# Layers 2 and 3 of the top MLP reworked: layer 2 puts batch rows on partitions, and the final dot product moves from TensorE to VectorE

A Trainium2 kernel in raw Bass, reviewed for correctness before it was run.

## The reference

~~~python
import numpy as np
import jax
import jax.numpy as jnp
def _softmax(x, axis=-1):
    return jax.nn.softmax(x, axis=axis)
def _gelu(x):
    return jax.nn.gelu(x, approximate=True)
def _silu(x):
    return jax.nn.silu(x)
def _sigmoid(x):
    return jax.nn.sigmoid(x)
def _layernorm(x, axis=-1, eps=1e-05):
    m = jnp.mean(x, axis=axis, keepdims=True)
    v = jnp.var(x, axis=axis, keepdims=True)
    return (x - m) / jnp.sqrt(v + eps)
def _scatter_add(tgt, idx, src, axis=0):
    return tgt.at[idx].add(src)
def _segment_sum(src, seg, n):
    return jax.ops.segment_sum(src, seg, n)
kernel_name = 'mk_dlrm_tower_d1_rec_r8_9862b5'
def setup_inputs(seed: int=0):
    np.random.seed(seed)
    _w = jnp.asarray
    def _rec_inputs():
        import jax
        import jax.numpy as jnp
        _tk = jax.random.key(seed)
        dense_ctx = jax.random.normal(jax.random.fold_in(_tk, 190), (2048, 16), jnp.float32)
        ids = jnp.stack([jax.random.randint(jax.random.fold_in(_tk, 200 + f), (2048,), 0, v, jnp.int32) for f, v in enumerate([125000, 12500, 12500, 1250, 1000, 1000, 12500, 1000, 12500, 12500, 1250, 1000, 1250, 1000, 1250, 12500, 1000, 12500, 1000, 1250, 1250, 1000, 1000, 1000, 1250, 1000, 1000])], axis=1)
        tbl_0 = 0.05 * jax.random.normal(jax.random.fold_in(_tk, 500 + 0), (125000, 128), jnp.float32)
        tbl_1 = 0.05 * jax.random.normal(jax.random.fold_in(_tk, 500 + 1), (12500, 128), jnp.float32)
        tbl_2 = 0.05 * jax.random.normal(jax.random.fold_in(_tk, 500 + 2), (12500, 128), jnp.float32)
        tbl_3 = 0.05 * jax.random.normal(jax.random.fold_in(_tk, 500 + 3), (1250, 128), jnp.float32)
        tbl_4 = 0.05 * jax.random.normal(jax.random.fold_in(_tk, 500 + 4), (1000, 128), jnp.float32)
        tbl_5 = 0.05 * jax.random.normal(jax.random.fold_in(_tk, 500 + 5), (1000, 128), jnp.float32)
        tbl_6 = 0.05 * jax.random.normal(jax.random.fold_in(_tk, 500 + 6), (12500, 128), jnp.float32)
        tbl_7 = 0.05 * jax.random.normal(jax.random.fold_in(_tk, 500 + 7), (1000, 128), jnp.float32)
        tbl_8 = 0.05 * jax.random.normal(jax.random.fold_in(_tk, 500 + 8), (12500, 128), jnp.float32)
        tbl_9 = 0.05 * jax.random.normal(jax.random.fold_in(_tk, 500 + 9), (12500, 128), jnp.float32)
        tbl_10 = 0.05 * jax.random.normal(jax.random.fold_in(_tk, 500 + 10), (1250, 128), jnp.float32)
        tbl_11 = 0.05 * jax.random.normal(jax.random.fold_in(_tk, 500 + 11), (1000, 128), jnp.float32)
        tbl_12 = 0.05 * jax.random.normal(jax.random.fold_in(_tk, 500 + 12), (1250, 128), jnp.float32)
        tbl_13 = 0.05 * jax.random.normal(jax.random.fold_in(_tk, 500 + 13), (1000, 128), jnp.float32)
        tbl_14 = 0.05 * jax.random.normal(jax.random.fold_in(_tk, 500 + 14), (1250, 128), jnp.float32)
        tbl_15 = 0.05 * jax.random.normal(jax.random.fold_in(_tk, 500 + 15), (12500, 128), jnp.float32)
        tbl_16 = 0.05 * jax.random.normal(jax.random.fold_in(_tk, 500 + 16), (1000, 128), jnp.float32)
        tbl_17 = 0.05 * jax.random.normal(jax.random.fold_in(_tk, 500 + 17), (12500, 128), jnp.float32)
        tbl_18 = 0.05 * jax.random.normal(jax.random.fold_in(_tk, 500 + 18), (1000, 128), jnp.float32)
        tbl_19 = 0.05 * jax.random.normal(jax.random.fold_in(_tk, 500 + 19), (1250, 128), jnp.float32)
        tbl_20 = 0.05 * jax.random.normal(jax.random.fold_in(_tk, 500 + 20), (1250, 128), jnp.float32)
        tbl_21 = 0.05 * jax.random.normal(jax.random.fold_in(_tk, 500 + 21), (1000, 128), jnp.float32)
        tbl_22 = 0.05 * jax.random.normal(jax.random.fold_in(_tk, 500 + 22), (1000, 128), jnp.float32)
        tbl_23 = 0.05 * jax.random.normal(jax.random.fold_in(_tk, 500 + 23), (1000, 128), jnp.float32)
        tbl_24 = 0.05 * jax.random.normal(jax.random.fold_in(_tk, 500 + 24), (1250, 128), jnp.float32)
        tbl_25 = 0.05 * jax.random.normal(jax.random.fold_in(_tk, 500 + 25), (1000, 128), jnp.float32)
        tbl_26 = 0.05 * jax.random.normal(jax.random.fold_in(_tk, 500 + 26), (1000, 128), jnp.float32)
        _rk = jax.random.fold_in(_tk, 7)
        W_top1 = 0.0521996 * jax.random.normal(jax.random.fold_in(_tk, 801), (367, 512), jnp.float32)
        W_top2 = 0.0441942 * jax.random.normal(jax.random.fold_in(_tk, 802), (512, 256), jnp.float32)
        W_top3 = 0.0625 * jax.random.normal(jax.random.fold_in(_tk, 803), (256, 1), jnp.float32)
        b_top1 = jnp.zeros((512,), jnp.float32)
        b_top2 = jnp.zeros((256,), jnp.float32)
        return (dense_ctx, ids, tbl_0, tbl_1, tbl_2, tbl_3, tbl_4, tbl_5, tbl_6, tbl_7, tbl_8, tbl_9, tbl_10, tbl_11, tbl_12, tbl_13, tbl_14, tbl_15, tbl_16, tbl_17, tbl_18, tbl_19, tbl_20, tbl_21, tbl_22, tbl_23, tbl_24, tbl_25, tbl_26, W_top1, b_top1, W_top2, b_top2, W_top3)
    dense_ctx, ids, tbl_0, tbl_1, tbl_2, tbl_3, tbl_4, tbl_5, tbl_6, tbl_7, tbl_8, tbl_9, tbl_10, tbl_11, tbl_12, tbl_13, tbl_14, tbl_15, tbl_16, tbl_17, tbl_18, tbl_19, tbl_20, tbl_21, tbl_22, tbl_23, tbl_24, tbl_25, tbl_26, W_top1, b_top1, W_top2, b_top2, W_top3 = _rec_inputs()
    def _L0_rec_setup():
        import jax, jax.numpy as jnp
        import numpy as np
        key = jax.random.key(seed)
        B, F, D = (2048, 27, 128)
        inputs = jax.random.normal(key, (B, F, D), dtype=jnp.float32)
        return {'inputs': inputs, 'num_feas': F}
    _L0_rec_all = _L0_rec_setup()
    _L0_rec_in = {k: v for k, v in _L0_rec_all.items() if k in ()}
    del _L0_rec_all
    return {'dense_ctx': dense_ctx, 'ids': ids, 'tbl_0': tbl_0, 'tbl_1': tbl_1, 'tbl_2': tbl_2, 'tbl_3': tbl_3, 'tbl_4': tbl_4, 'tbl_5': tbl_5, 'tbl_6': tbl_6, 'tbl_7': tbl_7, 'tbl_8': tbl_8, 'tbl_9': tbl_9, 'tbl_10': tbl_10, 'tbl_11': tbl_11, 'tbl_12': tbl_12, 'tbl_13': tbl_13, 'tbl_14': tbl_14, 'tbl_15': tbl_15, 'tbl_16': tbl_16, 'tbl_17': tbl_17, 'tbl_18': tbl_18, 'tbl_19': tbl_19, 'tbl_20': tbl_20, 'tbl_21': tbl_21, 'tbl_22': tbl_22, 'tbl_23': tbl_23, 'tbl_24': tbl_24, 'tbl_25': tbl_25, 'tbl_26': tbl_26, 'W_top1': W_top1, 'b_top1': b_top1, 'W_top2': W_top2, 'b_top2': b_top2, 'W_top3': W_top3}
def reference(dense_ctx, ids, tbl_0, tbl_1, tbl_2, tbl_3, tbl_4, tbl_5, tbl_6, tbl_7, tbl_8, tbl_9, tbl_10, tbl_11, tbl_12, tbl_13, tbl_14, tbl_15, tbl_16, tbl_17, tbl_18, tbl_19, tbl_20, tbl_21, tbl_22, tbl_23, tbl_24, tbl_25, tbl_26, W_top1, b_top1, W_top2, b_top2, W_top3):
    import jax
    import jax.numpy as jnp
    def _L0_rec_ref(inputs, num_feas):
        import jax, jax.numpy as jnp
        import numpy as np
        dot_products = jnp.einsum('bnd,bmd->bnm', inputs, inputs)
        r, c = np.tril_indices(num_feas, k=-1)
        flat_interactions = dot_products[:, c, r]
        return flat_interactions
    e = jnp.stack([tbl_0[ids[:, 0]], tbl_1[ids[:, 1]], tbl_2[ids[:, 2]], tbl_3[ids[:, 3]], tbl_4[ids[:, 4]], tbl_5[ids[:, 5]], tbl_6[ids[:, 6]], tbl_7[ids[:, 7]], tbl_8[ids[:, 8]], tbl_9[ids[:, 9]], tbl_10[ids[:, 10]], tbl_11[ids[:, 11]], tbl_12[ids[:, 12]], tbl_13[ids[:, 13]], tbl_14[ids[:, 14]], tbl_15[ids[:, 15]], tbl_16[ids[:, 16]], tbl_17[ids[:, 17]], tbl_18[ids[:, 18]], tbl_19[ids[:, 19]], tbl_20[ids[:, 20]], tbl_21[ids[:, 21]], tbl_22[ids[:, 22]], tbl_23[ids[:, 23]], tbl_24[ids[:, 24]], tbl_25[ids[:, 25]], tbl_26[ids[:, 26]]], axis=1)
    z = _L0_rec_ref(e, 27)
    z = z.reshape(z.shape[0], -1)
    h = jnp.concatenate([z, dense_ctx], axis=1)
    h = jnp.maximum(h @ W_top1 + b_top1, 0.0)
    h = jnp.maximum(h @ W_top2 + b_top2, 0.0)
    y = h @ W_top3
    return y
_drawn_inputs = setup_inputs
def setup_inputs(seed=0):
    import zlib
    import numpy as np
    out = dict(_drawn_inputs(seed))
    spreads = {'b_top1': (0.0, 0.1), 'b_top2': (0.0, 0.1)}
    factors = {}
    for name, (base, spread) in spreads.items():
        noise = np.random.default_rng([zlib.crc32(name.encode()), seed]).standard_normal(out[name].shape)
        drawn = base * np.exp(spread * noise) if base else spread * noise
        out[name] = jnp.asarray(drawn.astype(out[name].dtype))
    for name, factor in factors.items():
        out[name] = (out[name] * factor).astype(out[name].dtype)
    return out
~~~

## The kernel before

This version passed the check below.

~~~python
import concourse.bass as bass
from concourse import mybir
from contextlib import ExitStack
BATCH = 2048
FEATURES = 27
TABLE_ROWS = [125000, 12500, 12500, 1250, 1000, 1000, 12500, 1000, 12500, 12500, 1250, 1000, 1250, 1000, 1250, 12500,
              1000, 12500, 1000, 1250, 1250, 1000, 1000, 1000, 1250, 1000, 1000]
DIM = 128
DENSE = 16
HIDDEN1 = 512
HIDDEN2 = 256
P = 128
N_LOOKUP = 10
LOOKUP_ROWS = min(TABLE_ROWS)
LOOKUP = [f for f in range(FEATURES) if TABLE_ROWS[f] == LOOKUP_ROWS][:N_LOOKUP]
GATHER = [f for f in range(FEATURES) if f not in LOOKUP]
PART_ROWS = 8
LOOKUP_PARTS = LOOKUP_ROWS // PART_ROWS
EVEN_PARTS = LOOKUP_PARTS // 16 * 16
TABLE_LOADS = 2 * 16
ORDER = GATHER + LOOKUP
CHUNK = 256
N_CHUNKS = BATCH // CHUNK
GROUP = 4
LANE = CHUNK // GROUP
HALVES = CHUNK // P
COLS = GROUP * FEATURES
HALF_LANE = LANE // HALVES
DIST = (FEATURES - 1) // 2
N_TILES = (9, 9, 8)
K_TILES = len(N_TILES)
PAIR_ROWS = N_TILES[0] * DIST
DENSE_ROWS = (P - PAIR_ROWS, DENSE - (P - PAIR_ROWS), 0)
K_ROWS = tuple(PAIR_ROWS + d for d in DENSE_ROWS)
SLOT_SIZES = (4, 4, 3, 3, 3)
SLOTS = [list(range(sum(SLOT_SIZES[:g]), sum(SLOT_SIZES[:g + 1]))) for g in range(len(SLOT_SIZES))]
N_GATHERS = HALVES * len(SLOTS)
T_PER_BANK = 4
N_GRAMS = LANE // T_PER_BANK
HALF_GRAMS = N_GRAMS // HALVES
GRAMS_EACH = N_GRAMS // 2
UNIT_ROWS = 2
UNITS_PER_TABLE = PART_ROWS // UNIT_ROWS
N_UNITS = N_LOOKUP * UNITS_PER_TABLE
UNIT_RING = 4
ID_PARTS = 5
TABLES_PER_PART = N_LOOKUP // ID_PARTS
UNITS_PER_PART = N_UNITS // ID_PARTS
LATE_PART = 4
LOOKUP_BANKS = 2
GATHER_BANKS = 2
STAGES = 4
TABLES_AHEAD = 2
LAYERS = ("split", "layer1", "layer2", "layer3")
EARLY_UNITS = 24
GRAMS_FROM, GRAMS_TO = 0.08, 0.94
LAYERS_AT = (0.40, 0.62, 0.78, 0.90)
def merged(*timed):
    return [event for at, event in sorted((pair for events in timed for pair in events), key=lambda pair: pair[0])]
def spread(events, first=0.0, end=1.0, offset=0.5):
    return [(first + (end - first) * (n + offset) / len(events), event) for n, event in enumerate(events)]
def grams_of(c, h):
    return [("gram", c, h * HALF_GRAMS + b) for b in range(HALF_GRAMS)]
def gathers_of(c, h):
    return [("gather", c, h * len(SLOTS) + g) for g in range(len(SLOTS))]
def first_order():
    return merged(spread([("unit", 0, u) for u in range(N_UNITS)]), spread(gathers_of(0, 0), 0.05, 0.75))
def half_order(c, h):
    if h == 1:
        return merged(spread([("unit", c + 1, u) for u in range(EARLY_UNITS)]), spread(gathers_of(c, 1), offset=0.6),
                      spread(grams_of(c, 0), GRAMS_FROM, GRAMS_TO))
    events = [spread([("unit", c, u) for u in range(EARLY_UNITS, N_UNITS)]), spread(gathers_of(c, 0), offset=0.6),
              spread(grams_of(c - 1, 1), GRAMS_FROM, GRAMS_TO)]
    if c > 1:
        events.append([(at, (layer, c - 2, None)) for at, layer in zip(LAYERS_AT, LAYERS)])
    return merged(*events)
def last_order():
    c = N_CHUNKS - 1
    order = merged(spread(gathers_of(c, 1), offset=0.9), spread(grams_of(c, 0), 0.0, 0.4),
                   spread([(layer, c - 1, None) for layer in LAYERS], 0.4, 0.8))
    order += grams_of(c, 1)
    return order + [(layer, c, None) for layer in LAYERS]
def dlrm_tower(nc, dense_t, ids, lookup_ids, tables, w1, b1, w2, b2, w3, y_out):
    fp32, fp32r, i32 = mybir.dt.float32, mybir.dt.float32r, mybir.dt.int32
    ALU, ACT = mybir.AluOpType, mybir.ActivationFunctionType
    o1_tiles, o2_tiles = HIDDEN1 // P, HIDDEN2 // P
    LAYER_BANKS = 2
    TILES_PER_BANK = o1_tiles // LAYER_BANKS
    with ExitStack() as ctx:
        def sbuf(name, shape, dt=fp32):
            return ctx.enter_context(nc.sbuf_tensor(name, shape, dt))
        def psum(name):
            return ctx.enter_context(nc.psum_tensor(name, [P, 512], fp32))
        def semaphore(name):
            return ctx.enter_context(nc.semaphore(name))
        x_dram = nc.dram_tensor("gram_dram", [2, FEATURES, FEATURES, GROUP, LANE], fp32, kind="Internal").ap()
        identity = sbuf("identity", [P, P])
        index = [sbuf(f"index{p}", [P, HALVES, FEATURES], i32) for p in range(2)]
        rows = [sbuf(f"rows{g}", [P, len(SLOTS[g]) * DIM]) for g in range(len(SLOTS))]
        table_hi = sbuf("table_hi", [LOOKUP_PARTS, N_LOOKUP, PART_ROWS, DIM], fp32r)
        table_lo = sbuf("table_lo", [LOOKUP_PARTS, N_LOOKUP, PART_ROWS, DIM], fp32r)
        row_number_int = sbuf("row_number_int", [P, PART_ROWS], i32)
        row_number = sbuf("row_number", [P, PART_ROWS])
        ids_all = [sbuf(f"ids_all{part}", [P, TABLES_PER_PART, CHUNK], i32) for part in range(ID_PARTS)]
        one_hot = [sbuf(f"one_hot{i}", [LOOKUP_PARTS, UNIT_ROWS, CHUNK], fp32r) for i in range(UNIT_RING)]
        emb = [sbuf(f"emb{p}", [P, LANE, FEATURES, GROUP]) for p in range(2)]
        gram = [sbuf(f"gram{h}", [COLS, FEATURES, GROUP, HALF_LANE]) for h in range(HALVES)]
        z = sbuf("z", [P, K_TILES, CHUNK])
        z_hi = sbuf("z_hi", [P, K_TILES, CHUNK], fp32r)
        z_lo = sbuf("z_lo", [P, K_TILES, CHUNK], fp32r)
        w1_hi = sbuf("w1_hi", [P, K_TILES, HIDDEN1], fp32r)
        w1_lo = sbuf("w1_lo", [P, K_TILES, HIDDEN1], fp32r)
        STAGE_COLS = STAGES * PART_ROWS * DIM
        w1_flat = emb[1][:, :, :, :].rearrange("p t f s -> p (t f s)")[:, STAGE_COLS:STAGE_COLS + K_TILES * HIDDEN1]
        w1_sb = w1_flat.rearrange("p (k o) -> p k o", k=K_TILES)
        w2_sb = sbuf("w2_sb", [P, o1_tiles, HIDDEN2])
        w3_sb = sbuf("w3_sb", [P, o2_tiles])
        b1_sb = sbuf("b1_sb", [P, o1_tiles])
        b2_sb = sbuf("b2_sb", [P, o2_tiles])
        h1_rest = sbuf("h1_rest", [P, o1_tiles - K_TILES, CHUNK])
        h1 = [z[:, k, :] for k in range(K_TILES)] + [h1_rest[:, k, :] for k in range(o1_tiles - K_TILES)]
        h2_first = sbuf("h2_first", [P, CHUNK])
        h2 = [h2_first[:, :], h1[0]]
        y_sb = h1_rest[0:1, 0, :]
        gather_ps = [psum(f"gather_ps{i}") for i in range(GATHER_BANKS)]
        lookup_ps = [psum(f"lookup_ps{i}")[:, 0:CHUNK] for i in range(LOOKUP_BANKS)]
        gram_ps = [psum(f"gram_ps{i}") for i in range(2)]
        layer_ps = [psum(f"layer_ps{i}") for i in range(LAYER_BANKS)]
        w1_in = semaphore("w1_in")
        weights_in = semaphore("weights_in")
        ident_zero = semaphore("ident_zero")
        consts_ready = semaphore("consts_ready")
        row_number_ready = semaphore("row_number_ready")
        stage_in = [semaphore(f"stage_in{i}") for i in range(STAGES)]
        table_hi_ready = semaphore("table_hi_ready")
        table_lo_ready = semaphore("table_lo_ready")
        index_ready = [semaphore(f"index_ready{p}") for p in range(2)]
        rows_in = [semaphore(f"rows_in{g}") for g in range(len(SLOTS))]
        transposed = semaphore("transposed")
        gather_out = semaphore("gather_out")
        ids_ready = [semaphore(f"ids_ready{part}") for part in range(ID_PARTS)]
        unit_ready = semaphore("unit_ready")
        unit_free = semaphore("unit_free")
        lookup_out = semaphore("lookup_out")
        gram_full = semaphore("gram_full")
        gram_out_act = semaphore("gram_out_act")
        gram_out_dve = semaphore("gram_out_dve")
        x_written = [semaphore(f"x_written{h}") for h in range(HALVES)]
        z_ready = semaphore("z_ready")
        z_cleared = semaphore("z_cleared")
        z_hi_ready = semaphore("z_hi_ready")
        z_split = semaphore("z_split")
        w1_hi_ready = semaphore("w1_hi_ready")
        w1_split = semaphore("w1_split")
        l1_full = semaphore("l1_full")
        h1_ready = semaphore("h1_ready")
        l2_full = semaphore("l2_full")
        h2_ready = semaphore("h2_ready")
        l3_full = semaphore("l3_full")
        y_ready = semaphore("y_ready")
        y_stored = semaphore("y_stored")
        sp_passed = semaphore("sp_passed")
        pool_passed = semaphore("pool_passed")
        act_passed = semaphore("act_passed")
        ROWS_FREE = len(SLOTS)
        GATHER_FREE = GATHER_BANKS
        LOOKUP_FREE = LOOKUP_BANKS
        GRAM_FREE = 1
        DMA_FREE = 16
        L1_FREE = LAYER_BANKS
        L3_FREE = 1
        W1_EVEN = PAIR_ROWS // 16 * 16 - 16
        W1_LOADS = 2 * 16 * K_TILES
        WEIGHT_LOADS = 16 * 4
        X_WRITES = 16 * GROUP
        Z_READS = 16 * (K_TILES + 3)
        def settle(engine):
            passed = {nc.sync: sp_passed, nc.gpsimd: pool_passed, nc.scalar: act_passed}
            engine.sem_inc(passed[engine], 1)
        def copy_grams(copy, b, done):
            src = gram_ps[b % 2][0:COLS, 0:T_PER_BANK * COLS].rearrange("m (t n s) -> m n s t", s=GROUP, n=FEATURES)
            h, t = b // HALF_GRAMS, b % HALF_GRAMS * T_PER_BANK
            copy(gram[h][:, :, :, t:t + T_PER_BANK], src).then_inc(done, 1)
        def stage(i):
            flat = emb[1][:, :, :, :].rearrange("p t f s -> p (t f s)")
            return flat[0:LOOKUP_PARTS, i * PART_ROWS * DIM:(i + 1) * PART_ROWS * DIM]
        first_steps = half_order(0, 1) + half_order(1, 0)
        loop_steps = [event for c in (1, 2) for event in half_order(c, 1) + half_order(c + 1, 0)]
        block = ctx.enter_context(nc.Block())
        @block.sync
        def _(sp):
            for h in range(HALVES):
                sp.sem_inc(x_written[h], DMA_FREE)
            sp.sem_inc(z_ready, DMA_FREE)
            def load_index(c, p):
                sp.dma_start(index[p][:, :, :].rearrange("p h f -> p (h f)"), ids[bass.ds(c * P, P), :]).then_inc(index_ready[p], 16)
            def load_ids(c, part):
                src = lookup_ids[bass.ds(c, 1), part, :].rearrange("c b -> (c b)")
                sp.dma_start(ids_all[part][:, :, :].rearrange("p k b -> p (k b)"), src.partition_broadcast(P)
                             ).then_inc(ids_ready[part], 16)
            def load_table(k):
                src = tables[LOOKUP[k]].rearrange("(p r) d -> p (r d)", r=PART_ROWS)
                for part in (slice(0, EVEN_PARTS), slice(EVEN_PARTS, LOOKUP_PARTS)):
                    sp.dma_start(stage(k % STAGES)[part, :], src[part, :]).then_inc(stage_in[k % STAGES], 16)
            def prefetch_ids(c, part):
                sp.wait_ge(unit_ready, (c - 1) * N_UNITS + (part + 1) * UNITS_PER_PART)
                settle(sp)
                load_ids(c, part)
            def prefetch_index(c, p):
                sp.wait_ge(transposed, (c - 1) * N_GATHERS + ROWS_FREE)
                settle(sp)
                load_index(c, p)
            def load_dense(c):
                sp.wait_ge(l3_full, c + L3_FREE)
                settle(sp)
                sp.dma_start(z[PAIR_ROWS:K_ROWS[0], 0, :],
                             dense_t[0:DENSE_ROWS[0], bass.ds(c * CHUNK, CHUNK)]).then_inc(z_ready, 16)
                sp.dma_start(z[PAIR_ROWS:K_ROWS[1], 1, :],
                             dense_t[DENSE_ROWS[0]:DENSE, bass.ds(c * CHUNK, CHUNK)]).then_inc(z_ready, 16)
            def store_grams(c, p, h):
                sp.wait_ge(gram_out_act, c * GRAMS_EACH + (h + 1) * GRAMS_EACH // HALVES + GRAM_FREE)
                sp.wait_ge(gram_out_dve, c * GRAMS_EACH + (h + 1) * GRAMS_EACH // HALVES + GRAM_FREE)
                settle(sp)
                t_half = slice(h * HALF_LANE, (h + 1) * HALF_LANE)
                for s in range(GROUP):
                    sp.dma_start(x_dram[p, :, :, s, t_half], gram[h][s:COLS:GROUP, :, s, :]).then_inc(x_written[h], 16)
            def load_pairs(c, p):
                for h in range(HALVES):
                    sp.wait_ge(x_written[h], (c + 1) * X_WRITES + DMA_FREE)
                settle(sp)
                diagonal, base = (FEATURES + 1) * CHUNK, p * FEATURES * FEATURES * CHUNK
                for k in range(K_TILES):
                    src = bass.AP(x_dram.tensor, base + sum(N_TILES[:k]) * diagonal + CHUNK,
                                  [[diagonal, N_TILES[k]], [CHUNK, DIST], [1, CHUNK]])
                    sp.dma_start(z[0:N_TILES[k] * DIST, k, :], src).then_inc(z_ready, 16)
                src = bass.AP(x_dram.tensor, base + (DIST + 1) * CHUNK, [[diagonal, DIST], [1, CHUNK]])
                sp.dma_start(z[N_TILES[2] * DIST:PAIR_ROWS, 2, :], src).then_inc(z_ready, 16)
            load_index(0, 0)
            load_table(0)
            load_ids(0, 0)
            load_table(1)
            k0 = 0
            for k in range(K_TILES):
                for part in (slice(0, W1_EVEN), slice(W1_EVEN, K_ROWS[k])):
                    sp.dma_start(w1_sb[part, k, :], w1[k0 + part.start:k0 + part.stop, :]).then_inc(w1_in, 16)
                k0 += K_ROWS[k]
            for k in range(2, STAGES):
                load_table(k)
                load_ids(0, k - 1)
            load_index(1, 1)
            for k in range(STAGES, N_LOOKUP):
                sp.wait_ge(table_hi_ready, k - STAGES + 1)
                sp.wait_ge(table_lo_ready, k - STAGES + 1)
                load_table(k)
                if k - 1 < ID_PARTS:
                    load_ids(0, k - 1)
            for part in range(ID_PARTS):
                prefetch_ids(1, part)
            sp.dma_start(w2_sb[:, :, :], w2.rearrange("(k p) o -> p k o", p=P)).then_inc(weights_in, 16)
            sp.dma_start(w3_sb[:, :], w3).then_inc(weights_in, 16)
            sp.dma_start(b1_sb[:, :], b1).then_inc(weights_in, 16)
            sp.dma_start(b2_sb[:, :], b2).then_inc(weights_in, 16)
            sp.wait_ge(z_cleared, 1)
            def next_chunk(c, p):
                prefetch_index(c + 2, p)
                for part in range(LATE_PART - 1):
                    prefetch_ids(c + 2, part)
                store_grams(c, p, 0)
                prefetch_ids(c + 2, LATE_PART - 1)
            def step(c, p):
                store_grams(c - 1, 1 - p, 1)
                for part in range(LATE_PART, ID_PARTS):
                    prefetch_ids(c + 1, part)
                load_dense(c - 1)
                load_pairs(c - 1, 1 - p)
                sp.wait_ge(z_ready, (c - 1) * Z_READS + DMA_FREE)
                next_chunk(c, p)
            next_chunk(0, 0)
            with sp.Fori(0, N_CHUNKS // 2 - 1) as i:
                step(i * 2 + 1, 1)
                step(i * 2 + 2, 0)
            last = N_CHUNKS - 1
            store_grams(last - 1, 0, 1)
            load_dense(last - 1)
            load_pairs(last - 1, 0)
            sp.wait_ge(z_ready, (last - 1) * Z_READS + DMA_FREE)
            for h in range(HALVES):
                store_grams(last, 1, h)
            load_dense(last)
            load_pairs(last, 1)
            for part in range(LATE_PART):
                sp.wait_ge(ids_ready[part], (N_CHUNKS + 1) * 16)
            sp.wait_ge(index_ready[N_CHUNKS % 2], (N_CHUNKS // 2 + 1) * 16)
            sp.wait_ge(y_stored, 16 * N_CHUNKS + DMA_FREE)
        @block.gpsimd
        def _(pool):
            def gathers(c, p, use):
                pool.wait_ge(index_ready[p], (use + 1) * 16)
                settle(pool)
                for k in range(N_GATHERS):
                    h, g = divmod(k, len(SLOTS))
                    pool.wait_ge(transposed, c * N_GATHERS + k + 1)
                    settle(pool)
                    for j, n in enumerate(SLOTS[g]):
                        f = ORDER[n]
                        pool.indirect_dma_start(
                            rows[g][:, j * DIM:(j + 1) * DIM], None, tables[f],
                            bass.IndirectOffsetOnAxis(index[p][:, h, f:f + 1], 0)).then_inc(rows_in[g], 16)
            nc.gpsimd.iota(row_number_int[:, :], [[1, PART_ROWS]], base=0, channel_multiplier=PART_ROWS
                           ).then_inc(consts_ready, 1)
            nc.gpsimd.memset(identity[:, :], 0.0).then_inc(ident_zero, 1)
            pool.wait_ge(ident_zero, 1)
            nc.gpsimd.affine_select(out=identity[:, :], in_=identity[:, :], compare_op=ALU.not_equal, fill=1.0,
                                    base=0, pattern=[[-1, P]], channel_multiplier=1).then_inc(consts_ready, 1)
            with pool.Fori(0, N_CHUNKS // 2) as i:
                gathers(i * 2, 0, i)
                gathers(i * 2 + 1, 1, i)
        @block.tensor
        def _(pe):
            pe.sem_inc(transposed, ROWS_FREE)
            pe.sem_inc(unit_free, UNIT_RING)
            pe.sem_inc(l1_full, L1_FREE)
            pe.sem_inc(l3_full, L3_FREE)
            def gather(c, k):
                g = k % len(SLOTS)
                pe.wait_ge(rows_in[g], (c * HALVES + k // len(SLOTS) + 1) * 16 * len(SLOTS[g]))
                pe.wait_ge(gather_out, c * N_GATHERS + k + 1)
                for j in range(len(SLOTS[g])):
                    last = nc.tensor.transpose(gather_ps[k % GATHER_BANKS][:, j * P:(j + 1) * P],
                                               rows[g][:, j * DIM:(j + 1) * DIM], identity[:, :])
                last.then_inc(transposed, 1)
            def lookup_unit(c, u):
                k, part = divmod(u, UNITS_PER_TABLE)
                if part == 0:
                    pe.wait_ge(lookup_out, c * N_LOOKUP + k + 1)
                pe.wait_ge(unit_ready, c * N_UNITS + u + 1)
                for r in range(UNIT_ROWS):
                    row = part * UNIT_ROWS + r
                    for table in (table_hi, table_lo):
                        last = nc.tensor.matmul(lookup_ps[k % LOOKUP_BANKS], table[:, k, row, :],
                                                one_hot[u % UNIT_RING][:, r, :],
                                                start=(row == 0 and table is table_hi),
                                                stop=(row == PART_ROWS - 1 and table is table_lo))
                last.then_inc(unit_free, 1)
            def gram_bank(c, p, b):
                if b % HALF_GRAMS == 0:
                    h = b // HALF_GRAMS
                    pe.wait_ge(gather_out, (c * HALVES + h + 1) * len(SLOTS) + GATHER_FREE)
                    pe.wait_ge(lookup_out, (c + 1) * N_LOOKUP + LOOKUP_FREE)
                pe.wait_ge(gram_out_dve if b % 2 else gram_out_act, c * GRAMS_EACH + b // 2 + 1)
                for t in range(T_PER_BANK):
                    group = emb[p][:, b * T_PER_BANK + t, :, :].rearrange("d f s -> d (f s)")
                    last = nc.tensor.matmul(gram_ps[b % 2][0:COLS, t * COLS:(t + 1) * COLS], group, group,
                                            start=True, stop=True)
                last.then_inc(gram_full, 1)
            def layer1(c):
                pe.wait_ge(z_split, c + 1)
                pe.wait_ge(y_ready, c + 1)
                for bank in range(LAYER_BANKS):
                    for j in range(TILES_PER_BANK):
                        o = bank * TILES_PER_BANK + j
                        halves = ((w1_hi, z_hi), (w1_hi, z_lo), (w1_lo, z_hi))
                        products = [(k, w_half, z_half) for k in range(K_TILES) for w_half, z_half in halves]
                        for n, (k, w_half, z_half) in enumerate(products):
                            last = nc.tensor.matmul(layer_ps[bank][:, j * CHUNK:(j + 1) * CHUNK],
                                                    w_half[0:K_ROWS[k], k, o * P:(o + 1) * P],
                                                    z_half[0:K_ROWS[k], k, :],
                                                    start=(n == 0), stop=(n == len(products) - 1))
                    last.then_inc(l1_full, 1)
            def layer2(c):
                for o in range(o2_tiles):
                    for k in range(o1_tiles):
                        if o == 0 and k % TILES_PER_BANK == 0:
                            pe.wait_ge(h1_ready, c * LAYER_BANKS + k // TILES_PER_BANK + 1)
                        last = nc.tensor.matmul(layer_ps[o][:, 0:CHUNK], w2_sb[:, k, o * P:(o + 1) * P], h1[k],
                                                start=(k == 0), stop=(k == o1_tiles - 1))
                    last.then_inc(l2_full, 1)
            def layer3(c):
                for k in range(o2_tiles):
                    pe.wait_ge(h2_ready, c * o2_tiles + k + 1)
                    last = nc.tensor.matmul(layer_ps[0][0:1, 0:CHUNK], w3_sb[:, k:k + 1], h2[k],
                                            start=(k == 0), stop=(k == o2_tiles - 1))
                last.then_inc(l3_full, 1)
            def run(c0, p0, order):
                for what, c, k in order:
                    if what == "gram":
                        gram_bank(c0 + c, (p0 + c) % 2, k)
                    elif what == "gather":
                        gather(c0 + c, k)
                    elif what == "unit":
                        lookup_unit(c0 + c, k)
                    elif what == "layer1":
                        layer1(c0 + c)
                    elif what == "layer2":
                        layer2(c0 + c)
                    elif what == "layer3":
                        layer3(c0 + c)
            pe.wait_ge(consts_ready, 2)
            for what, c, k in first_order():
                if what == "gather":
                    gather(c, k)
                else:
                    if c == 0 and k % UNITS_PER_TABLE == 0:
                        pe.wait_ge(table_hi_ready, k // UNITS_PER_TABLE + 1)
                        pe.wait_ge(table_lo_ready, k // UNITS_PER_TABLE + 1)
                    lookup_unit(c, k)
            run(0, 0, first_steps)
            pe.wait_ge(weights_in, WEIGHT_LOADS)
            pe.wait_ge(w1_split, 1)
            with pe.Fori(0, N_CHUNKS // 2 - 1) as i:
                run(i * 2, 0, loop_steps)
            run(0, 0, last_order())
        @block.scalar
        def _(act):
            act.sem_inc(gather_out, GATHER_FREE)
            act.sem_inc(lookup_out, LOOKUP_FREE)
            act.sem_inc(gram_out_act, GRAM_FREE)
            act.sem_inc(y_ready, 1)
            act.sem_inc(y_stored, DMA_FREE)
            def copy_gather(c, p, k):
                h, g = divmod(k, len(SLOTS))
                n0, n = SLOTS[g][0], len(SLOTS[g])
                act.wait_ge(transposed, c * N_GATHERS + k + 1 + ROWS_FREE)
                dst = emb[p][:, h * HALF_LANE:(h + 1) * HALF_LANE, n0:n0 + n, :].rearrange("d t f s -> d f t s")
                src = gather_ps[k % GATHER_BANKS][:, 0:n * P].rearrange("d (f t s) -> d f t s", f=n, s=GROUP)
                nc.scalar.activation(dst, src, ACT.Copy).then_inc(gather_out, 1)
            def copy_lookup(c, p, k):
                act.wait_ge(unit_free, c * N_UNITS + (k + 1) * UNITS_PER_TABLE + UNIT_RING)
                src = lookup_ps[k % LOOKUP_BANKS].rearrange("d (t s) -> d t s", s=GROUP)
                nc.scalar.activation(emb[p][:, :, len(GATHER) + k, :], src, ACT.Copy).then_inc(lookup_out, 1)
            def relu1(c):
                act.wait_ge(y_stored, c * 16 + DMA_FREE)
                for bank in range(LAYER_BANKS):
                    act.wait_ge(l1_full, c * LAYER_BANKS + bank + 1 + L1_FREE)
                    for j in range(TILES_PER_BANK):
                        o = bank * TILES_PER_BANK + j
                        last = nc.scalar.activation(h1[o], layer_ps[bank][:, j * CHUNK:(j + 1) * CHUNK],
                                                    ACT.Relu, bias=b1_sb[:, o:o + 1])
                    last.then_inc(h1_ready, 1)
            def relu2(c):
                for o in range(o2_tiles):
                    act.wait_ge(l2_full, c * o2_tiles + o + 1)
                    nc.scalar.activation(h2[o], layer_ps[o][:, 0:CHUNK], ACT.Relu, bias=b2_sb[:, o:o + 1]
                                         ).then_inc(h2_ready, 1)
            def copy_y(c):
                act.wait_ge(l3_full, c + 1 + L3_FREE)
                nc.scalar.activation(y_sb, layer_ps[0][0:1, 0:CHUNK], ACT.Copy).then_inc(y_ready, 1)
                act.wait_ge(y_ready, c + 2)
                settle(act)
                act.dma_start(y_out[bass.ds(c * CHUNK, CHUNK), :].rearrange("b o -> o b"),
                              y_sb).then_inc(y_stored, 16)
            def run(c0, p0, order):
                for what, c, k in order:
                    if what == "gram":
                        if k % HALF_GRAMS == 0 and c > 0:
                            act.wait_ge(x_written[k // HALF_GRAMS], (c0 + c) * X_WRITES + DMA_FREE)
                        if k % 2 == 0:
                            act.wait_ge(gram_full, (c0 + c) * N_GRAMS + k + 1)
                            copy_grams(nc.scalar.copy, k, gram_out_act)
                    elif what == "gather":
                        copy_gather(c0 + c, (p0 + c) % 2, k)
                    elif what == "unit":
                        if k % UNITS_PER_TABLE == UNITS_PER_TABLE - 1:
                            copy_lookup(c0 + c, (p0 + c) % 2, k // UNITS_PER_TABLE)
                    elif what == "layer1":
                        relu1(c0 + c)
                    elif what == "layer2":
                        relu2(c0 + c)
                    elif what == "layer3":
                        copy_y(c0 + c)
            def table_high(k):
                act.wait_ge(stage_in[k % STAGES], (k // STAGES + 1) * TABLE_LOADS)
                nc.scalar.activation(table_hi[:, k, :, :].rearrange("p r d -> p (r d)"), stage(k % STAGES), ACT.Copy
                                     ).then_inc(table_hi_ready, 1)
            for n in range(TABLES_AHEAD):
                table_high(n)
            act.wait_ge(w1_in, W1_LOADS)
            for k in range(K_TILES):
                last = nc.scalar.activation(w1_hi[0:K_ROWS[k], k, :], w1_sb[0:K_ROWS[k], k, :], ACT.Copy)
            last.then_inc(w1_hi_ready, 1)
            for what, c, k in first_order():
                table, part = divmod(k, UNITS_PER_TABLE)
                if what == "gather":
                    copy_gather(c, c, k)
                elif part == UNITS_PER_TABLE - 1:
                    if table + TABLES_AHEAD < N_LOOKUP:
                        table_high(table + TABLES_AHEAD)
                    copy_lookup(c, c, table)
            act.wait_ge(table_lo_ready, N_LOOKUP)
            act.wait_ge(w1_split, 1)
            run(0, 0, first_steps)
            act.wait_ge(weights_in, WEIGHT_LOADS)
            with act.Fori(0, N_CHUNKS // 2 - 1) as i:
                run(i * 2, 0, loop_steps)
            run(0, 0, last_order())
        @block.vector
        def _(dve):
            dve.sem_inc(gram_out_dve, GRAM_FREE)
            def make_unit(c, u):
                k, part = divmod(u, UNITS_PER_TABLE)
                if u % UNITS_PER_PART == 0:
                    dve.wait_ge(ids_ready[u // UNITS_PER_PART], (c + 1) * 16)
                dve.wait_ge(unit_free, c * N_UNITS + u + 1)
                table_ids = ids_all[u // UNITS_PER_PART][0:LOOKUP_PARTS, k % TABLES_PER_PART, :]
                for r in range(UNIT_ROWS):
                    row = part * UNIT_ROWS + r
                    last = nc.vector.tensor_scalar(one_hot[u % UNIT_RING][:, r, :], table_ids,
                                                   row_number[0:LOOKUP_PARTS, row:row + 1], None, ALU.is_equal)
                last.then_inc(unit_ready, 1)
            def table_low(k):
                dve.wait_ge(table_hi_ready, k + 1)
                nc.vector.tensor_tensor(table_lo[:, k, :, :].rearrange("p r d -> p (r d)"), stage(k % STAGES),
                                        table_hi[:, k, :, :].rearrange("p r d -> p (r d)").bitcast(fp32),
                                        ALU.subtract).then_inc(table_lo_ready, 1)
            def split_z(c):
                dve.wait_ge(z_ready, (c + 1) * Z_READS + DMA_FREE)
                dve.wait_ge(l1_full, c * LAYER_BANKS + L1_FREE)
                nc.vector.tensor_copy(z_hi[:, :, :], z[:, :, :]).then_inc(z_hi_ready, 1)
                dve.wait_ge(z_hi_ready, c + 1)
                nc.vector.tensor_tensor(z_lo[:, :, :], z[:, :, :], z_hi[:, :, :].bitcast(fp32), ALU.subtract
                                        ).then_inc(z_split, 1)
            def run(c0, order, end=None):
                for what, c, k in order:
                    if what == "gram":
                        if k % HALF_GRAMS == 0 and c > 0:
                            dve.wait_ge(x_written[k // HALF_GRAMS], (c0 + c) * X_WRITES + DMA_FREE)
                        if k % 2 == 1:
                            dve.wait_ge(gram_full, (c0 + c) * N_GRAMS + k + 1)
                            copy_grams(nc.vector.tensor_copy, k, gram_out_dve)
                    elif what == "unit":
                        ahead, u = divmod(k + UNIT_RING, N_UNITS)
                        if end is None or (c + ahead) * N_UNITS + u < end:
                            make_unit(c0 + c + ahead, u)
                    elif what == "split":
                        split_z(c0 + c)
            nc.vector.memset(z[:, :, :], 0.0).then_inc(z_cleared, 1)
            dve.wait_ge(consts_ready, 1)
            nc.vector.tensor_copy(row_number[:, :], row_number_int[:, :]).then_inc(row_number_ready, 1)
            dve.wait_ge(row_number_ready, 1)
            for k in range(N_LOOKUP):
                if k == TABLES_AHEAD:
                    dve.wait_ge(w1_hi_ready, 1)
                    for n in range(K_TILES):
                        last = nc.vector.tensor_tensor(w1_lo[0:K_ROWS[n], n, :], w1_sb[0:K_ROWS[n], n, :],
                                                       w1_hi[0:K_ROWS[n], n, :].bitcast(fp32), ALU.subtract)
                    last.then_inc(w1_split, 1)
                table_low(k)
                for u in range(k * UNITS_PER_TABLE, (k + 1) * UNITS_PER_TABLE):
                    make_unit(0, u)
            for u in range(UNIT_RING):
                make_unit(1, u)
            run(0, first_steps)
            with dve.Fori(0, N_CHUNKS // 2 - 1) as i:
                run(i * 2, loop_steps)
            run(0, last_order(), N_CHUNKS * N_UNITS)
def layer1_row_order():
    order, dense = [], FEATURES * (FEATURES - 1) // 2
    for k in range(K_TILES):
        n0 = sum(N_TILES[:k])
        elements = [n * (FEATURES + 1) + d for n in range(n0, n0 + N_TILES[k]) for d in range(1, DIST + 1)]
        if k == 2:
            elements += [n * (FEATURES + 1) + DIST + 1 for n in range(DIST)]
        for m, n in (divmod(e, FEATURES) for e in elements):
            hi, lo = max(ORDER[n], ORDER[m]), min(ORDER[n], ORDER[m])
            order.append(hi * (hi - 1) // 2 + lo)
        order += list(range(dense, dense + DENSE_ROWS[k]))
        dense += DENSE_ROWS[k]
    return order
def kernel(**inputs):
    import numpy as np
    import concourse.bacc as bacc
    from concourse.bass_utils import run_bass_kernel_spmd
    def columns(v):
        return np.ascontiguousarray(np.asarray(v).reshape(-1, P).T)
    ids = (np.asarray(inputs["ids"]).reshape(N_CHUNKS, GROUP, LANE, FEATURES).transpose(0, 2, 1, 3)
           .reshape(N_CHUNKS, CHUNK, FEATURES))
    ids = np.concatenate([ids, ids[:1]])
    nc = bacc.Bacc("TRN2", target_bir_lowering=False, num_devices=1, dynamic_dma_scratch_size=8192)
    arrays = {
        "dense_t": np.ascontiguousarray(np.asarray(inputs["dense_ctx"]).T),
        "ids": np.ascontiguousarray(ids.reshape(N_CHUNKS + 1, HALVES, P, FEATURES).transpose(0, 2, 1, 3)
                                    .reshape((N_CHUNKS + 1) * P, HALVES * FEATURES)),
        "lookup_ids": np.ascontiguousarray(ids[:, :, LOOKUP].transpose(0, 2, 1)
                                           .reshape(N_CHUNKS + 1, ID_PARTS, TABLES_PER_PART * CHUNK)),
        "w1": np.ascontiguousarray(np.asarray(inputs["W_top1"])[layer1_row_order()]),
        "b1": columns(inputs["b_top1"]),
        "w2": np.asarray(inputs["W_top2"]),
        "b2": columns(inputs["b_top2"]),
        "w3": columns(inputs["W_top3"]),
    }
    for f in range(FEATURES):
        arrays[f"tbl_{f}"] = np.asarray(inputs[f"tbl_{f}"])
    aps = {k: nc.dram_tensor(k, v.shape, mybir.dt.from_np(v.dtype), kind="ExternalInput").ap()
           for k, v in arrays.items()}
    y = nc.dram_tensor("y", (BATCH, 1), mybir.dt.float32, kind="ExternalOutput").ap()
    dlrm_tower(nc, aps["dense_t"], aps["ids"], aps["lookup_ids"], [aps[f"tbl_{f}"] for f in range(FEATURES)],
               aps["w1"], aps["b1"], aps["w2"], aps["b2"], aps["w3"], y)
    result = run_bass_kernel_spmd(nc, [arrays], core_ids=[0])
    return result.results[0]["y"]
~~~

## The change

The change swaps the operands of layer 2 so that each half of a chunk gives a `[128 batch, 256 hidden]` PSUM tile. VectorE then finishes the tower: it adds a broadcast `b2` in place, and one `scalar_tensor_tensor` does ReLU, the multiply by a broadcast `w3` and the row sum into `y_sb[:, h]`. This removes the thin layer-3 matmuls and two ScalarE steps, and it frees `z` for the next chunk once layer 2 ends. The DMA scratch is cut to 4096 bytes to make room for the two broadcast weight tiles.

~~~diff
--- before.py
+++ after.py
@@ -113,16 +113,15 @@
         STAGE_COLS = STAGES * PART_ROWS * DIM
         w1_flat = emb[1][:, :, :, :].rearrange("p t f s -> p (t f s)")[:, STAGE_COLS:STAGE_COLS + K_TILES * HIDDEN1]
         w1_sb = w1_flat.rearrange("p (k o) -> p k o", k=K_TILES)
         w2_sb = sbuf("w2_sb", [P, o1_tiles, HIDDEN2])
-        w3_sb = sbuf("w3_sb", [P, o2_tiles])
+        w3_sb = sbuf("w3_sb", [P, HIDDEN2])
         b1_sb = sbuf("b1_sb", [P, o1_tiles])
-        b2_sb = sbuf("b2_sb", [P, o2_tiles])
+        b2_sb = sbuf("b2_sb", [P, HIDDEN2])
+        y_sb = sbuf("y_sb", [P, HALVES])
         h1_rest = sbuf("h1_rest", [P, o1_tiles - K_TILES, CHUNK])
         h1 = [z[:, k, :] for k in range(K_TILES)] + [h1_rest[:, k, :] for k in range(o1_tiles - K_TILES)]
-        h2_first = sbuf("h2_first", [P, CHUNK])
-        h2 = [h2_first[:, :], h1[0]]
-        y_sb = h1_rest[0:1, 0, :]
+        h2 = sbuf("h2", [P, HIDDEN2])
         gather_ps = [psum(f"gather_ps{i}") for i in range(GATHER_BANKS)]
         lookup_ps = [psum(f"lookup_ps{i}")[:, 0:CHUNK] for i in range(LOOKUP_BANKS)]
         gram_ps = [psum(f"gram_ps{i}") for i in range(2)]
         layer_ps = [psum(f"layer_ps{i}") for i in range(LAYER_BANKS)]
@@ -154,10 +153,9 @@
         w1_split = semaphore("w1_split")
         l1_full = semaphore("l1_full")
         h1_ready = semaphore("h1_ready")
         l2_full = semaphore("l2_full")
-        h2_ready = semaphore("h2_ready")
-        l3_full = semaphore("l3_full")
+        biased = semaphore("biased")
         y_ready = semaphore("y_ready")
         y_stored = semaphore("y_stored")
         sp_passed = semaphore("sp_passed")
         pool_passed = semaphore("pool_passed")
@@ -167,9 +165,9 @@
         LOOKUP_FREE = LOOKUP_BANKS
         GRAM_FREE = 1
         DMA_FREE = 16
         L1_FREE = LAYER_BANKS
-        L3_FREE = 1
+        L2_FREE = HALVES
         W1_EVEN = PAIR_ROWS // 16 * 16 - 16
         W1_LOADS = 2 * 16 * K_TILES
         WEIGHT_LOADS = 16 * 4
         X_WRITES = 16 * GROUP
@@ -210,9 +208,9 @@
                 sp.wait_ge(transposed, (c - 1) * N_GATHERS + ROWS_FREE)
                 settle(sp)
                 load_index(c, p)
             def load_dense(c):
-                sp.wait_ge(l3_full, c + L3_FREE)
+                sp.wait_ge(l2_full, c * HALVES + L2_FREE)
                 settle(sp)
                 sp.dma_start(z[PAIR_ROWS:K_ROWS[0], 0, :],
                              dense_t[0:DENSE_ROWS[0], bass.ds(c * CHUNK, CHUNK)]).then_inc(z_ready, 16)
                 sp.dma_start(z[PAIR_ROWS:K_ROWS[1], 1, :],
@@ -256,11 +254,11 @@
                     load_ids(0, k - 1)
             for part in range(ID_PARTS):
                 prefetch_ids(1, part)
             sp.dma_start(w2_sb[:, :, :], w2.rearrange("(k p) o -> p k o", p=P)).then_inc(weights_in, 16)
-            sp.dma_start(w3_sb[:, :], w3).then_inc(weights_in, 16)
+            sp.dma_start(w3_sb[:, :], w3.partition_broadcast(P)).then_inc(weights_in, 16)
             sp.dma_start(b1_sb[:, :], b1).then_inc(weights_in, 16)
-            sp.dma_start(b2_sb[:, :], b2).then_inc(weights_in, 16)
+            sp.dma_start(b2_sb[:, :], b2.partition_broadcast(P)).then_inc(weights_in, 16)
             sp.wait_ge(z_cleared, 1)
             def next_chunk(c, p):
                 prefetch_index(c + 2, p)
                 for part in range(LATE_PART - 1):
@@ -319,9 +317,9 @@
         def _(pe):
             pe.sem_inc(transposed, ROWS_FREE)
             pe.sem_inc(unit_free, UNIT_RING)
             pe.sem_inc(l1_full, L1_FREE)
-            pe.sem_inc(l3_full, L3_FREE)
+            pe.sem_inc(l2_full, L2_FREE)
             def gather(c, k):
                 g = k % len(SLOTS)
                 pe.wait_ge(rows_in[g], (c * HALVES + k // len(SLOTS) + 1) * 16 * len(SLOTS[g]))
                 pe.wait_ge(gather_out, c * N_GATHERS + k + 1)
@@ -354,9 +352,9 @@
                                             start=True, stop=True)
                 last.then_inc(gram_full, 1)
             def layer1(c):
                 pe.wait_ge(z_split, c + 1)
-                pe.wait_ge(y_ready, c + 1)
+                pe.wait_ge(y_ready, (c + 1) * HALVES)
                 for bank in range(LAYER_BANKS):
                     for j in range(TILES_PER_BANK):
                         o = bank * TILES_PER_BANK + j
                         halves = ((w1_hi, z_hi), (w1_hi, z_lo), (w1_lo, z_hi))
@@ -367,21 +365,15 @@
                                                     z_half[0:K_ROWS[k], k, :],
                                                     start=(n == 0), stop=(n == len(products) - 1))
                     last.then_inc(l1_full, 1)
             def layer2(c):
-                for o in range(o2_tiles):
+                for h in range(HALVES):
                     for k in range(o1_tiles):
-                        if o == 0 and k % TILES_PER_BANK == 0:
+                        if h == 0 and k % TILES_PER_BANK == 0:
                             pe.wait_ge(h1_ready, c * LAYER_BANKS + k // TILES_PER_BANK + 1)
-                        last = nc.tensor.matmul(layer_ps[o][:, 0:CHUNK], w2_sb[:, k, o * P:(o + 1) * P], h1[k],
+                        last = nc.tensor.matmul(layer_ps[h][:, 0:HIDDEN2], h1[k][:, h * P:(h + 1) * P], w2_sb[:, k, :],
                                                 start=(k == 0), stop=(k == o1_tiles - 1))
                     last.then_inc(l2_full, 1)
-            def layer3(c):
-                for k in range(o2_tiles):
-                    pe.wait_ge(h2_ready, c * o2_tiles + k + 1)
-                    last = nc.tensor.matmul(layer_ps[0][0:1, 0:CHUNK], w3_sb[:, k:k + 1], h2[k],
-                                            start=(k == 0), stop=(k == o2_tiles - 1))
-                last.then_inc(l3_full, 1)
             def run(c0, p0, order):
                 for what, c, k in order:
                     if what == "gram":
                         gram_bank(c0 + c, (p0 + c) % 2, k)
@@ -392,10 +384,8 @@
                     elif what == "layer1":
                         layer1(c0 + c)
                     elif what == "layer2":
                         layer2(c0 + c)
-                    elif what == "layer3":
-                        layer3(c0 + c)
             pe.wait_ge(consts_ready, 2)
             for what, c, k in first_order():
                 if what == "gather":
                     gather(c, k)
@@ -414,9 +404,8 @@
         def _(act):
             act.sem_inc(gather_out, GATHER_FREE)
             act.sem_inc(lookup_out, LOOKUP_FREE)
             act.sem_inc(gram_out_act, GRAM_FREE)
-            act.sem_inc(y_ready, 1)
             act.sem_inc(y_stored, DMA_FREE)
             def copy_gather(c, p, k):
                 h, g = divmod(k, len(SLOTS))
                 n0, n = SLOTS[g][0], len(SLOTS[g])
@@ -428,28 +417,20 @@
                 act.wait_ge(unit_free, c * N_UNITS + (k + 1) * UNITS_PER_TABLE + UNIT_RING)
                 src = lookup_ps[k % LOOKUP_BANKS].rearrange("d (t s) -> d t s", s=GROUP)
                 nc.scalar.activation(emb[p][:, :, len(GATHER) + k, :], src, ACT.Copy).then_inc(lookup_out, 1)
             def relu1(c):
-                act.wait_ge(y_stored, c * 16 + DMA_FREE)
                 for bank in range(LAYER_BANKS):
                     act.wait_ge(l1_full, c * LAYER_BANKS + bank + 1 + L1_FREE)
                     for j in range(TILES_PER_BANK):
                         o = bank * TILES_PER_BANK + j
                         last = nc.scalar.activation(h1[o], layer_ps[bank][:, j * CHUNK:(j + 1) * CHUNK],
                                                     ACT.Relu, bias=b1_sb[:, o:o + 1])
                     last.then_inc(h1_ready, 1)
-            def relu2(c):
-                for o in range(o2_tiles):
-                    act.wait_ge(l2_full, c * o2_tiles + o + 1)
-                    nc.scalar.activation(h2[o], layer_ps[o][:, 0:CHUNK], ACT.Relu, bias=b2_sb[:, o:o + 1]
-                                         ).then_inc(h2_ready, 1)
-            def copy_y(c):
-                act.wait_ge(l3_full, c + 1 + L3_FREE)
-                nc.scalar.activation(y_sb, layer_ps[0][0:1, 0:CHUNK], ACT.Copy).then_inc(y_ready, 1)
-                act.wait_ge(y_ready, c + 2)
+            def store_y(c):
+                act.wait_ge(y_ready, (c + 2) * HALVES)
                 settle(act)
-                act.dma_start(y_out[bass.ds(c * CHUNK, CHUNK), :].rearrange("b o -> o b"),
-                              y_sb).then_inc(y_stored, 16)
+                act.dma_start(y_out[bass.ds(c * CHUNK, CHUNK), :].rearrange("(h p) o -> p (h o)", p=P),
+                              y_sb[:, :]).then_inc(y_stored, 16)
             def run(c0, p0, order):
                 for what, c, k in order:
                     if what == "gram":
                         if k % HALF_GRAMS == 0 and c > 0:
@@ -463,12 +444,10 @@
                         if k % UNITS_PER_TABLE == UNITS_PER_TABLE - 1:
                             copy_lookup(c0 + c, (p0 + c) % 2, k // UNITS_PER_TABLE)
                     elif what == "layer1":
                         relu1(c0 + c)
-                    elif what == "layer2":
-                        relu2(c0 + c)
                     elif what == "layer3":
-                        copy_y(c0 + c)
+                        store_y(c0 + c)
             def table_high(k):
                 act.wait_ge(stage_in[k % STAGES], (k // STAGES + 1) * TABLE_LOADS)
                 nc.scalar.activation(table_hi[:, k, :, :].rearrange("p r d -> p (r d)"), stage(k % STAGES), ACT.Copy
                                      ).then_inc(table_hi_ready, 1)
@@ -495,8 +474,9 @@
             run(0, 0, last_order())
         @block.vector
         def _(dve):
             dve.sem_inc(gram_out_dve, GRAM_FREE)
+            dve.sem_inc(y_ready, HALVES)
             def make_unit(c, u):
                 k, part = divmod(u, UNITS_PER_TABLE)
                 if u % UNITS_PER_PART == 0:
                     dve.wait_ge(ids_ready[u // UNITS_PER_PART], (c + 1) * 16)
@@ -518,8 +498,17 @@
                 nc.vector.tensor_copy(z_hi[:, :, :], z[:, :, :]).then_inc(z_hi_ready, 1)
                 dve.wait_ge(z_hi_ready, c + 1)
                 nc.vector.tensor_tensor(z_lo[:, :, :], z[:, :, :], z_hi[:, :, :].bitcast(fp32), ALU.subtract
                                         ).then_inc(z_split, 1)
+            def layer3(c):
+                dve.wait_ge(y_stored, c * 16 + DMA_FREE)
+                for h in range(HALVES):
+                    dve.wait_ge(l2_full, c * HALVES + h + 1 + L2_FREE)
+                    nc.vector.tensor_tensor(layer_ps[h][:, 0:HIDDEN2], layer_ps[h][:, 0:HIDDEN2], b2_sb[:, :], ALU.add
+                                            ).then_inc(biased, 1)
+                    dve.wait_ge(biased, c * HALVES + h + 1)
+                    nc.vector.scalar_tensor_tensor(h2[:, :], layer_ps[h][:, 0:HIDDEN2], 0.0, w3_sb[:, :], ALU.max,
+                                                   ALU.mult, accum_out=y_sb[:, h:h + 1]).then_inc(y_ready, 1)
             def run(c0, order, end=None):
                 for what, c, k in order:
                     if what == "gram":
                         if k % HALF_GRAMS == 0 and c > 0:
@@ -532,8 +521,10 @@
                         if end is None or (c + ahead) * N_UNITS + u < end:
                             make_unit(c0 + c + ahead, u)
                     elif what == "split":
                         split_z(c0 + c)
+                    elif what == "layer3":
+                        layer3(c0 + c)
             nc.vector.memset(z[:, :, :], 0.0).then_inc(z_cleared, 1)
             dve.wait_ge(consts_ready, 1)
             nc.vector.tensor_copy(row_number[:, :], row_number_int[:, :]).then_inc(row_number_ready, 1)
             dve.wait_ge(row_number_ready, 1)
@@ -548,8 +539,9 @@
                 for u in range(k * UNITS_PER_TABLE, (k + 1) * UNITS_PER_TABLE):
                     make_unit(0, u)
             for u in range(UNIT_RING):
                 make_unit(1, u)
+            dve.wait_ge(weights_in, WEIGHT_LOADS)
             run(0, first_steps)
             with dve.Fori(0, N_CHUNKS // 2 - 1) as i:
                 run(i * 2, loop_steps)
             run(0, last_order(), N_CHUNKS * N_UNITS)
@@ -574,9 +566,9 @@
         return np.ascontiguousarray(np.asarray(v).reshape(-1, P).T)
     ids = (np.asarray(inputs["ids"]).reshape(N_CHUNKS, GROUP, LANE, FEATURES).transpose(0, 2, 1, 3)
            .reshape(N_CHUNKS, CHUNK, FEATURES))
     ids = np.concatenate([ids, ids[:1]])
-    nc = bacc.Bacc("TRN2", target_bir_lowering=False, num_devices=1, dynamic_dma_scratch_size=8192)
+    nc = bacc.Bacc("TRN2", target_bir_lowering=False, num_devices=1, dynamic_dma_scratch_size=4096)
     arrays = {
         "dense_t": np.ascontiguousarray(np.asarray(inputs["dense_ctx"]).T),
         "ids": np.ascontiguousarray(ids.reshape(N_CHUNKS + 1, HALVES, P, FEATURES).transpose(0, 2, 1, 3)
                                     .reshape((N_CHUNKS + 1) * P, HALVES * FEATURES)),
@@ -584,10 +576,10 @@
                                            .reshape(N_CHUNKS + 1, ID_PARTS, TABLES_PER_PART * CHUNK)),
         "w1": np.ascontiguousarray(np.asarray(inputs["W_top1"])[layer1_row_order()]),
         "b1": columns(inputs["b_top1"]),
         "w2": np.asarray(inputs["W_top2"]),
-        "b2": columns(inputs["b_top2"]),
-        "w3": columns(inputs["W_top3"]),
+        "b2": np.asarray(inputs["b_top2"]),
+        "w3": np.asarray(inputs["W_top3"]).reshape(-1),
     }
     for f in range(FEATURES):
         arrays[f"tbl_{f}"] = np.asarray(inputs[f"tbl_{f}"])
     aps = {k: nc.dram_tensor(k, v.shape, mybir.dt.from_np(v.dtype), kind="ExternalInput").ap()
~~~

## The check

The check is the build for the chip, then a run in the instruction-level simulator with its race detector on. The run must end, and the outputs must be finite and agree with the reference within bounds. The ways it can end:

A. it passes
B. a data race: two accesses to the same memory (SBUF, PSUM or DRAM) that nothing orders, a PSUM bank conflict among them
C. a semaphore race: a wait that different increments can meet, or an increment or clear that is not ordered with a wait and can change what the wait sees
D. deadlock or hang: instructions wait on each other for ever, whether the build finds the cycle, the simulator stops, or the run times out
E. NaN or inf turns up in an output or on the way
F. wrong values: finite, but they differ from the reference by more than the check allows
G. a read of memory that was never written or still holds another tile's data, or an access out of bounds
H. the build refuses the kernel: no space, an operand or instruction that the hardware rules do not allow, or a check of the builder such as low-precision accumulation
I. the chip stops the program with an error

## The review, before the run

**PSUM `layer_ps`.**
- PE writes it in layer 1, ACT reads it in `relu1`, PE writes it again in `layer2`, and DVE reads and writes it in `layer3`.
- `layer2` with h=0 waits `h1_ready` 2c+1 before bank 0 and 2c+2 at k=2. Both relu reads of a bank therefore end before that bank is overwritten.
- DVE waits `l2_full` at 2c+h+3. The counter holds 2 initially and gains one per bank, so bank h is complete. PE may then be in bank 1 while DVE is in bank 0, which are different banks.
- `pe.wait_ge(y_ready, (c + 1) * HALVES)` starts from DVE's 2 and gains 2 per chunk, so layer 1 of chunk c+1 follows both reductions of chunk c.
- Every group begins with `start=True`. VectorE's in-place write does not need the written bits.

**`z` / `h1`.**
- `h2` no longer aliases `h1[0]`, so `load_dense(c)` may wait `l2_full` at 2c+2, the end of layer 2 of chunk c-1.
- That point follows `split_z` (through `z_split`) and `relu1` (through `h1_ready`), so no reader or writer of `z` remains.
- `relu1` drops its `y_stored` wait. `y_sb` has left `h1_rest`, and `l1_full` of chunk c follows layer 2 of c-1 in PE order.

**`y_sb`.**
- DVE waits `y_stored` at 16c+16, with 16 given initially, so the previous store has ended.
- ACT waits `y_ready` at 2c+4 before the DMA, so both columns are written. Only one store is in flight at a time.
- SP's final wait of 144 matches 16 + 8·16.

**`h2`, write after write on DVE.** The wait on `biased` 2c+h+1 stands between successive writes. It is signalled by an add issued after the previous reduction. The earlier code already relies on in-order completion (`last.then_inc(unit_ready, 1)` covers two writes). The same wait covers the add-to-reduction dependency in PSUM.

**Deadlock.**
- PE, ACT and DVE walk the same merged list from `first_steps` on. DVE `layer3` needs PE `layer2`, an earlier event, and ACT's previous store. ACT's store needs DVE at the same event.
- DVE's new `weights_in` wait comes after it has made units 0–39 of chunk 0 and four of chunk 1. SP needs `unit_ready` ≥ 40 to pass `prefetch_ids(1, 4)` and load the weights, so there is no cycle.
- Layers run for chunks 0–5 in the loop and 6–7 in `last_order()`.

**Space.** The SBUF tensors sum to about 222,728 bytes per partition. The limit is about 225,100 (from 229,376 − 4,096). With 8,192 of scratch it would not have fitted. At 16 bytes per descriptor, 4,096 bytes hold about 256 per engine. Up to 17 gathers in flight need about 9 each, 153 in all.

**Operand rules.** The Trainium skill's PSUM page allows a VectorE instruction one tensor input from PSUM, and 4-byte writes there. Both new instructions take one PSUM and one SBUF input, all fp32.

**Layout.**
- lhsT is `[128 hidden, 128 batch]` and rhs is `[128 hidden, 256]`. `w2_sb[p, k, o]` matches `h1[k]`.
- The column order of `z` is batch order, so row p of half h is batch c·256 + h·128 + p. The store's `"(h p) o -> p (h o)"` agrees.
- `b2` and `w3` are now one-dimensional and broadcast as the ids already are.

**Numerics.** (x max 0)·w3 summed in fp32 is the reference's last layer. `b2` is added before the max.

**Least trust.**
- The output store `y_out[...].rearrange("(h p) o -> p (h o)", p=P)` merges a size-1 inner dimension and leaves a last step of 128 elements. The skill's DMA page says such a pattern lowers to one descriptor per element, which is slow but legal; 256 descriptors are few. The earlier `"c b -> (c b)"` shows that size-1 dimensions can be merged, though there the size-1 dimension is the outer one. A builder check on contiguity is the remaining risk.
- Next is `accum_out` on `scalar_tensor_tensor`: it must sum, not fold with `op1`, and must not add to unwritten `y_sb`.

Chances: A 0.76, B 0.04, C 0.02, D 0.02, E 0.01, F 0.04, G 0.01, H 0.09, I 0.01.
Forecast: A

## The result

The version was refused by the build.

~~~text
ValueError: Your last dimension for y ap.ap=[[1, 128], [128, 2]] isn't contiguous! This results in O(n) DMAs for 1 element each. Fix or silence with `dma_start(..., allow_slow_non_contiguous=True)` or `with nc.allow_non_contiguous_dma(reason=...)`, which add [1, 1] padding
  line 403, in dlrm_tower: @block.scalar
  line 473, in _: run(i * 2, 0, loop_steps)
  line 449, in run: store_y(c0 + c)
  line 431, in store_y: act.dma_start(y_out[bass.ds(c * CHUNK, CHUNK), :].rearrange("(h p) o -> p (h o)", p=P),
~~~

## The repair

A later version passed the same check. Against the failing version:

~~~diff
--- before.py
+++ after.py
@@ -429,7 +429,7 @@
                 act.wait_ge(y_ready, (c + 2) * HALVES)
                 settle(act)
                 act.dma_start(y_out[bass.ds(c * CHUNK, CHUNK), :].rearrange("(h p) o -> p (h o)", p=P),
-                              y_sb[:, :]).then_inc(y_stored, 16)
+                              y_sb[:, :], allow_slow_non_contiguous=True).then_inc(y_stored, 16)
             def run(c0, p0, order):
                 for what, c, k in order:
                     if what == "gram":
~~~

## Why

**The fault.** The new store in `store_y` is:

`act.dma_start(y_out[bass.ds(c * CHUNK, CHUNK), :].rearrange("(h p) o -> p (h o)", p=P), y_sb[:, :])`

The slice of `y_out` for one chunk is `[256, 1]`, with consecutive batch rows one element apart. Splitting 256 as `(h p)` with p = 128 gives h a count of 2 and a step of 128, and p a count of 128 and a step of 1. The size-1 dimension `o` merges into h. Reordered to `p (h o)`, the destination becomes 128 entries of step 1, then 2 entries of step 128. This is the `[[1, 128], [128, 2]]` that the message prints for `y`.

The last dimension has two elements that lie 128 fp32 elements, or 512 bytes, apart. No run is longer than one element, so one chunk's store is 256 separate 4-byte pieces. In this raw Bass kernel the builder refuses a DMA of this shape unless the call, or a context around it, says that it is wanted: "This results in O(n) DMAs for 1 element each." The call carries no such flag and stands in no such context.

**Why the old store passed.** It wrote `y_out[...].rearrange("b o -> o b")` from one SBUF row. Its last dimension was b, 256 elements of step 1. The change moved the batch from the free dimension of one partition to 128 partitions by two columns, and that turned the DRAM side into a strided pattern.

**When it stops.** `first_steps` is `half_order(0, 1) + half_order(1, 0)`. Layer events are added only when `c > 1`, so it has none. The first `store_y` that ScalarE's code builds is therefore in the `Fori` body, which agrees with the traceback line `run(i * 2, 0, loop_steps)`. The refusal comes while the ScalarE block is being traced. The VectorE block stands after it in the code, so this failure says nothing about the new VectorE `layer3`.

**The repair.** Its only change is `allow_slow_non_contiguous=True` on this DMA. It meets the builder's objection by accepting the pattern. By the message, the option adds `[1, 1]` padding, a dimension of one element. The stride stays, and so does the per-element transfer. The flag thus silences a performance check and does not restore a contiguous store.

No wrong address had to be cured. Row p of half h goes to offset h·128 + p of the chunk, which is the layout that `layer2` produces. The repaired version passed the full check with every other line unchanged. The swapped layer-2 operands, the in-place PSUM add, `accum_out`, the new semaphore counts and the 4096-byte scratch were therefore not what the build refused, and the check accepted them. The operand swap enters through the layout that it gave the store.

**Not settled.** No run shows how long the eight strided stores take, or whether a contiguous layout would be faster. A store of one column per half would have a last dimension of one element, which might satisfy the builder but still moves 4-byte pieces; a transpose before the store might give contiguous runs (neither was run).

## On a chip

Nothing shown suggests wrong results on a chip: the pattern names each of the 256 destination elements once and at the right place, and the repaired version passed in the simulator. The harm would be speed, since the Trainium skill's page "DMA: Bandwidth & Descriptors" says that a strided last dimension lowers to one descriptor per element and that transfers below 512 bytes miss line rate. No chip run is shown.

## The review in hindsight

The review found the line. It put the output store under least trust, described it as leaving "a last step of 128 elements", and wrote that "A builder check on contiguity is the remaining risk". It then chose A and gave H only 0.09.

The step that went wrong is "slow but legal; 256 descriptors are few". A statement about what such a pattern costs was taken to mean that the builder accepts it by default. The small descriptor count was taken as reassurance, though nothing showed that the builder's rule depends on a count. The precedent offered, `"c b -> (c b)"`, answers whether a size-1 dimension can be merged. It says nothing about a strided last dimension, because its b has step 1.

The code held a better clue. No direct DMA in the passing version has a last dimension of several elements with a step above 1: `load_pairs` ends in `[1, CHUNK]`, the `w2` load keeps `o` last, and the old output store kept b last. The same `(h p)` to `p h` layout does occur, for `b1`, `b2` and `w3`, but there `columns` builds it on the host so that the DMA reads contiguous rows. The new store was the first with a strided last dimension, and it carried no flag.

The other conclusions on counts, banks, space and operands agree with the later pass.

## What to carry to other kernels

When a change moves a result from one partition's row to many partitions, write out the `[step, count]` list of the DRAM side of its store. If the last dimension has several elements and a step other than 1, expect the builder to refuse the DMA in raw Bass, as here, unless the call or a context around it allows it, even when every address is right. A pattern that the hardware would carry out slowly is not thereby one that the build accepts: look for a DMA of the same form that already passes, or for the explicit flag. The flag keeps the per-element transfer, so its cost remains.
